# A change to a kernel

A Trainium2 kernel in raw Bass. Each change is traced through the code before it is run; then its result is given, and at the end why.

## The inputs

The reference program's inputs, by name, type and shape:

~~~text
x: float32 [3125, 128]
src: int32 [100000]
dst: int32 [100000]
edge_type_200: int32 [100000]
edge_weight1: float32 [100000, 1]
L0_gnn_V1: float32 [8, 128, 128]
L0_gnn_comp1: float32 [200, 8]
L0_gnn_loop1: float32 [128, 128]
L0_gnn_bias1: float32 [128]
L0_gnn_V2: float32 [8, 128, 128]
L0_gnn_comp2: float32 [200, 8]
L0_gnn_loop2: float32 [128, 128]
L0_gnn_bias2: float32 [128]
L1_gnn_W1: float32 [128, 128]
L1_gnn_b1: float32 [128]
L1_gnn_W2: float32 [128, 128]
L1_gnn_b2: float32 [128]
~~~

## The kernel

This version passes the check below. Parts that the changes do not touch are left out, as marked.

~~~python
from contextlib import ExitStack
import concourse.bass as bass
import numpy as np
from concourse import mybir
ALU = mybir.AluOpType
ACT = mybir.ActivationFunctionType
AX = mybir.AxisListType
F32, F16, BF16, I32 = mybir.dt.float32, mybir.dt.float16, mybir.dt.bfloat16, mybir.dt.int32
P = 128
N, D, E, R, NB = 3125, 128, 100000, 200, 8
GROUPS = -(-N // P)
LAST_ROWS = N - (GROUPS - 1) * P
# ... lines 13 to 18 left out
PASS = 7
PASSES = 3
# ... lines 21 to 28 left out
CARRIED_SLABS, FIRST_CARRIED, CARRIED_BLOCKS = 2, 16, 24
FIRST_TILES = 16
CHUNK = 8
SLOTS_RING = 8
RING = SLOTS_RING * CHUNK
CHUNKS = TILES // CHUNK
CPG = 4
NODES = P // CPG
SRC_BLOCKS = GROUPS
# ... lines 38 to 42 left out
KEYS = SRC_BLOCKS * TW
HALF = CHUNK // 2
HALVES = CHUNKS * 2
HALF_MAX_AT = 13
HN = HALF_MAX_AT + TW
PE_ROW = CHUNK + 2
HALF_ROW = HALF + 1
# ... lines 50 to 57 stand in the diff
COEF_RING = 8
ET = 8
ET_CHUNKS = TILES // ET
RH = R // 2
TYPE_ROWS, TYPE_COLS = 125, E // 125
PAD_DST = 4000
EPS = 1e-5
def after(eng, sem, value):
    if isinstance(value, int) and value <= 0:
        return
    eng.wait_ge(sem, value)
def quad_slabs(q):
    return min(QUAD, GROUPS - q * QUAD) if isinstance(q, int) else QUAD
def is_group(g, number):
    return isinstance(g, int) and g == number
class Chain:
    def __init__(self, eng, sem, base=0):
        self.eng, self.sem, self.at, self.count = eng, sem, base, 0
# ... lines 76 to 92 left out
def prepare(nc, io, t):
    x, src, dst, norm = io["x"], io["src"], io["dst"], io["edge_weight1"]
    with ExitStack() as ctx:
        sb = lambda n, s, d: ctx.enter_context(nc.sbuf_tensor("pre_" + n, s, d))
        sem = lambda n: ctx.enter_context(nc.semaphore("pre_" + n))
        raw_src, raw_dst = sb("raw_src", [P, RAW, P], I32), sb("raw_dst", [P, RAW, P], I32)
# ... lines 99 to 116 left out
        ps = lambda n: ctx.enter_context(nc.psum_tensor("pre_" + n, [P, 512], F32))
# ... lines 118 to 129 left out
        rows = (E - full) // P
# ... lines 131 to 133 left out
        def edge_loads(eng, raw, flat_dram, done):
            eng.dma_start(raw[:, 0:RAW - 1, :], flat_dram[0:full].rearrange("(c q e) -> q c e", q=P, e=P)).then_inc(done, 16)
            eng.dma_start(raw[0:rows, RAW - 1, :], flat_dram[full:full + rows * P].rearrange("(q e) -> q e", e=P)).then_inc(done, 16)
            eng.dma_start(raw[rows:rows + 1, RAW - 1, 0:tail], flat_dram[full + rows * P:E].rearrange("(q e) -> q e", q=1)).then_inc(done, 16)
        @block.sync
        def _(sp):
# ... lines 140 to 150 left out
            for l, name in enumerate(("L0_gnn_comp1", "L0_gnn_comp2")):
                for h in range(2):
                    sp.dma_start(comp[:, h, l * NB:(l + 1) * NB], io[name][h * RH:(h + 1) * RH, :]).then_inc(comp_in, 16)
            for i, name in enumerate(("L0_gnn_V1", "L0_gnn_V2")):
                sp.dma_start(t.V[i][:, :, :], io[name].rearrange("b d o -> d b o")).then_inc(w_in, 16)
            for i, name in enumerate(("L0_gnn_loop1", "L0_gnn_loop2", "L1_gnn_W1", "L1_gnn_W2")):
                sp.dma_start(t.W[i][:, :], io[name]).then_inc(w_in, 16)
            for i, name in enumerate(("L0_gnn_bias1", "L0_gnn_bias2")):
                sp.dma_start(t.bias_row[i][:, :], io[name].rearrange("(a n) -> a n", a=1)).then_inc(w_in, 16)
            for i, name in enumerate(("L1_gnn_b1", "L1_gnn_b2")):
                sp.dma_start(t.bias_all[i][:, :], io[name].rearrange("(a n) -> a n", a=1).to_broadcast([P, D])).then_inc(w_in, 16)
            sp.dma_start(t.bias_col[:, :], io["L1_gnn_b1"].rearrange("(p a) -> p a", a=1)).then_inc(w_in, 16)
# ... lines 163 to 168 left out
        def _(act):
            act.wait_ge(pads_set, 4)
            edge_loads(act, raw_src, src, src_in)
            act.dma_start(raw_type[:, :], io["edge_type_200"].rearrange("(q e) -> q e", e=TYPE_COLS)).then_inc(type_in, 16)
# ... lines 173 to 187 left out
            for out, pair, done in ((t.dst, ps_dst, dst_t), (t.norm, ps_norm, norm_t)):
                act.wait_ge(done, 1)
                nc.scalar.activation(out[:, 0:4 * P], pair[0][:, :], ACT.Copy).then_inc(columns_kept, 1)
                nc.scalar.activation(out[:, 4 * P:TILES], pair[1][:, 0:TILES - 4 * P], ACT.Copy).then_inc(columns_kept, 1)
# ... lines 192 to 253 left out
        def _(dve):
# ... lines 255 to 282 left out
            v.tensor_tensor(diag[0][:, :, :], t.ident[:, :].unsqueeze(1).to_broadcast(cols),
                            t_min[:, :].unsqueeze(2).to_broadcast(cols), ALU.mult).then_inc(low_ready, 1)
# ... lines 285 to 288 left out
            v.tensor_tensor(diag[1][:, :, :], t.ident[:, :].unsqueeze(1).to_broadcast(cols),
                            t_max[:, :].unsqueeze(2).to_broadcast(cols), ALU.mult).then_inc(high_ready, 1)
# ... lines 291 to 378 left out
class Coefficients:
    def __init__(self, nc, io, t, ctx, name):
        self.nc, self.io, self.t = nc, io, t
        sem = lambda n: semaphore(nc, t, ctx, f"{name}_{n}")
        self.etype = ctx.enter_context(nc.sbuf_tensor(f"{name}_types", [RH, 2, ET * P], BF16))
        self.onehot = ctx.enter_context(nc.sbuf_tensor(f"{name}_onehot", [RH, 2, 2, ET * P], BF16))
        self.ps = ctx.enter_context(nc.psum_tensor(f"{name}_ps", [P, 512], F32))
# ... lines 386 to 388 left out
    def load(self, eng, m, s):
        after(eng, self.onehot_ready, m - 1)
        count = ET * P if not isinstance(m, int) else min(ET * P, E - m * ET * P)
        rows = self.t.types_dram.rearrange("(a n) -> a n", a=1)
# ... lines 393 to 420 left out
class Finish:
    def __init__(self, nc, t, ctx, name, layer, whole=True):
        self.nc, self.t, self.layer, self.in_chunks = nc, t, layer, not whole
        sb = lambda n, s, d: ctx.enter_context(nc.sbuf_tensor(f"{name}_{n}", s, d))
        sem = lambda n: semaphore(nc, t, ctx, f"{name}_{n}")
# ... lines 426 to 529 left out
    def dve_parts(self, dve, g):
        t, v, k = self.t, self.nc.vector, Chain(dve, self.chain, 8 * g + 4)
        after(dve, self.parts_kept, g if self.in_chunks else 2 * g)
# ... lines 533 to 541 left out
def relational_layer(nc, io, t, layer, rows_in, rows_out):
    name = f"rel{layer}"
    with ExitStack() as ctx:
        sb = lambda n, s, d: ctx.enter_context(nc.sbuf_tensor(f"{name}_{n}", s, d))
        sem = lambda n: semaphore(nc, t, ctx, f"{name}_{n}")
        ps = lambda n: ctx.enter_context(nc.psum_tensor(f"{name}_{n}", [P, 512], F32))
        idx = [sb(f"idx{i}", [P, n * CHUNK], I32) for i, n in enumerate((2, 2, 4))]
# ... lines 549 to 560 left out
        node_ids = t.ps_c[:, 384:384 + SRC_BLOCKS]
        if layer == 0:
            M = [sb(f"M{i}", [P, CHUNK, KEYS], BF16) for i in range(2)]
            lo = [sb(f"lo{i}", [P, CHUNK, P], BF16) for i in range(2)]
            A = [sb(f"A{i}", [P, SRC_BLOCKS, ZW], F16) for i in range(2)]
# ... lines 566 to 569 left out
            co = Coefficients(nc, io, t, ctx, name)
            sources, ps_p = 2, [ps("ps_p")]
        else:
            ps_early = t.carried[1]
            early_in, row_in = [sem(f"early_in{s}") for s in range(2)], sem("root_row_in")
            early_done, early_kept = sem("early_done"), sem("early_kept")
            root_row = sb("root_row", [P, QUAD * P], F32)
            roots, roots_t = t.norm[:, 5 * P:5 * P + GROUPS], t.norm[0:GROUPS, 0:P]
# ... lines 578 to 584 stand in the diff
        src_in = [sem(f"src_row_in{i}") for i in range(sources)]
        split_chain, split_done = sem("split_chain"), sem("split_done")
        pick_ready, picked, row_ready = sem("pick_ready"), sem("picked"), sem("row_ready")
        block = ctx.enter_context(nc.Block())
        AHEAD = 6
        LEAD = 4
# ... lines 591 to 595 left out
        def groups(eng, body):
            for g in range(4):
                loop[1] = g // 2
                body(g, g % 2)
            ends = (FIRST_EARLY, STATIC) if layer else (GROUPS - 3,)
            for begin, end in zip((4,) + ends, ends):
                loop[0] = begin
                with eng.Fori(begin // 2, end // 2) as pair:
                    loop[1] = pair
                    for parity in range(2):
                        body(pair * 2 + parity, parity)
            for g in range(ends[-1], GROUPS):
                loop[1] = g // 2
                body(g, g % 2)
        def chunks_of(g):
            return CHUNKS - (GROUPS - 1) * CPG if is_group(g, GROUPS - 1) else CPG
        def makes(g, j):
            return layer == 0 and not (isinstance(g, int) and g * CPG + j + AHEAD >= ET_CHUNKS)
        loop = [0, 0]
        def place(parity, j, ahead=0):
            e = parity * CPG + j + ahead
            return loop[1] * (SLOTS_RING + 1) + (e // SLOTS_RING * (SLOTS_RING + 1) + e % SLOTS_RING)
        def is_picked(c):
            return layer == 1 and not (isinstance(c, int) and c >= PICKED)
        def unit_of(g, j):
# ... lines 621 to 624 left out
            return g - FIRST_EARLY if loop[0] == FIRST_EARLY and j == 2 else None
        def blocks_of(u):
            first = u // QUADS * PASS if isinstance(u, int) else 0
            return first, first + PASS
        def bank(b, n):
            return b[:, 0:n * CN].rearrange("p (a n) -> p a n", n=CN)
        def half_bank(b):
# ... lines 632 to 643 stand in the diff
                odd = s % 2
                if late:
                    return PICKED // 2 * (CHUNK * 14 - 4 * odd) + (half - PICKED // 2) * (CHUNK * 16)
# ... lines 647 to 653 stand in the diff
            def stage(which, c):
                n = (2, 2, 4)[which] * CHUNK
                g_.tensor_copy(idx[which][:, :], t.idx[:, bass.ds(c * CHUNK, n)]).then_inc(idx_ready, 1)
            def half_way(c, m, s):
# ... lines 658 to 660 left out
                else:
                    before = (c + 1 - LEAD) + (c + 1 - LEAD) // SLOTS_RING if isinstance(c, int) else (c + 1 - LEAD) + (m + (s + 1 - LEAD) // SLOTS_RING)
                    hold(pool, picked, 2 * before + 2 if not (isinstance(c, int) and at + 2 > PICKED) else 2 * (PICKED + PICKED // SLOTS_RING))
            def chunk(m, s, is_end=False, late=False):
                c = m * SLOTS_RING + s
                hold(pool, edges_done, c - LEAD)
                landed = (ring_even, ring_odd)[s % 2]
                hold(pool, landed, landings(m * (SLOTS_RING // 2) + s // 2, s, late))
# ... lines 669 to 672 left out
                which, start = (s // 2, s % 2) if s < 4 else (2, s - 4)
                for i in range(gathers(s, late)):
                    if isinstance(c, int) and c * CHUNK + i >= GATHERED:
                        break
                    if i == HALF:
                        half_way(c, m, s)
                    n = start * CHUNK + i
                    g_.indirect_dma_start(ring[:, s * CHUNK + i, :], None, rows_in,
                                          bass.IndirectOffsetOnAxis(ap=idx[which][:, n:n + 1], axis=0)).then_inc(landed, 16)
            def ahead_of(c, h):
# ... lines 683 to 685 left out
                elif c == 3:
                    hold(pool, split_done, 4 + h)
                elif c >= 4 and h == 1:
                    hold(pool, picked, 2 * c - 4)
                elif c >= 4:
                    hold(pool, picked if c == 4 else edges_done, 2 if c == 4 else c - 4)
            for c in range(FIRST_TILES // CHUNK if layer == 0 else 0, SLOTS_RING):
                landed = (ring_even, ring_odd)[c % 2]
                hold(pool, landed, landings(c // 2, c))
                if c == SLOTS_RING - 2:
                    stage(0, SLOTS_RING)
                for i in range(c * CHUNK, c * CHUNK + (CHUNK if layer == 0 and c < 4 else gathers(c))):
                    if i % HALF == 0:
                        ahead_of(c, i // HALF % 2)
                    g_.indirect_dma_start(ring[:, i, :], None, rows_in, bass.IndirectOffsetOnAxis(ap=t.idx[:, i:i + 1], axis=0))\
                      .then_inc(landed, 16)
            rounds = CHUNKS // SLOTS_RING
            with pool.Fori(1, PICKED // SLOTS_RING if layer else rounds) as m:
                for s in range(SLOTS_RING):
                    chunk(m, s)
            if layer == 1:
                for s in range(SLOTS_RING):
                    chunk(PICKED // SLOTS_RING, s, late=True)
            for s in range(CHUNKS % SLOTS_RING):
                chunk(rounds, s, is_end=True, late=layer == 1)
        if layer == 0:
            @block.sync
# ... lines 713 to 724 stand in the diff
                def group(g, parity):
                    for j in range(chunks_of(g)):
                        if makes(g, j):
                            co.load(sp, g * CPG + (j + AHEAD), (j + AHEAD) % 4)
# ... lines 729 to 737 stand in the diff
                groups(sp, group)
                sp.wait_ge(a_kept, HALVES)
                store_slab(GROUPS - 1, (GROUPS - 1) % 2)
                sp.wait_ge(a_out, 16 * GROUPS)
        else:
            @block.sync
            def _(sp):
                def load_sources(c, s, freed):
                    after(sp, pick_ready, freed)
                    rows = io["src"].rearrange("(a n) -> a n", a=1)
                    sp.dma_start(src_row[s][:, :], rows[:, bass.ds(c * (CHUNK * P) + (CHUNK - 1) * P, P)].to_broadcast([P, P]))\
                      .then_inc(src_in[s], 16)
                def load_extra(c, freed):
                    after(sp, pick_ready, freed)
                    rows = io["src"].rearrange("(a n) -> a n", a=1)
                    sp.dma_start(extra_row[:, :], rows[:, bass.ds(c * (CHUNK * P) + (CHUNK - 2) * P, P)].to_broadcast([P, P]))\
                      .then_inc(extra_in, 16)
                def load_early(u, s):
                    b0, b1 = blocks_of(u)
# ... lines 757 to 759 left out
                    sp.dma_start(t.early_slots[s][:, 0:n, :, :].rearrange("p n b d -> p n (b d)"),
                                 t.A_dram[bass.ds(q * QUAD, n), :, b0 * P:b1 * P].rearrange("n p d -> p n d")).then_inc(early_in[s], 16)
                    if b0 == 0:
                        sp.wait_ge(early_kept, u + EARLY_BIAS)
                        sp.dma_start(root_row[:, 0:n * P], t.root_dram[bass.ds(q * QUAD, n), :].rearrange("(a n) d -> a (n d)", a=1).to_broadcast([P, n * P]))\
                          .then_inc(row_in, 16)
                def group(g, parity):
                    for j in range(chunks_of(g)):
                        c = g * CPG + j
                        if is_picked(c + (SOURCES - 1)):
                            freed = 0 if isinstance(c, int) and c == 0 else 2 * place(parity, j, -1) + 2
                            load_sources(c + (SOURCES - 1), (j + SOURCES - 1) % SOURCES, freed)
                        if parity == 0 and j == 2 and is_picked(c + (EXTRA - 2)):
                            load_extra(c + (EXTRA - 2), 2 * (SLOTS_RING + 1) * loop[1])
# ... lines 774 to 779 left out
                for k in range(SOURCES - 1):
                    load_sources(k, k, 0)
# ... lines 782 to 791 left out
        def _(dve):
# ... lines 793 to 801 left out
            def match_nodes(c, s):
                shape = [P, CHUNK, TW]
                v.tensor_tensor(match[s], t.rel[:, bass.ds(c * CHUNK, CHUNK)].unsqueeze(2).to_broadcast(shape),
                                nodes.unsqueeze(1).to_broadcast(shape), ALU.is_equal).then_inc(match_ready, 1)
            def build_lo(c, s):
                after(dve, m_free, c)
                shape = [P, CHUNK, P]
                v.tensor_tensor(lo[s][:, :, :], lows.unsqueeze(1).to_broadcast(shape),
                                t.src_lo[:, bass.ds(c * CHUNK, CHUNK)].unsqueeze(2).to_broadcast(shape), ALU.is_equal)
            def build_keys(c, s):
                shape = [P, CHUNK, KEYS]
                v.tensor_tensor(M[s][:, :, :], keys.unsqueeze(1).to_broadcast(shape),
                                t.key[:, bass.ds(c * CHUNK, CHUNK)].unsqueeze(2).to_broadcast(shape), ALU.is_equal).then_inc(m_ready, 1)
            def weigh(c, s, slot=0):
                after(dve, edges_done, c - 1)
# ... lines 817 to 821 left out
                v.tensor_tensor(C[s][:, :, :, :], match[s].unsqueeze(2).to_broadcast(shape),
                                t.coef[layer][:, bass.ds(first, CHUNK), :].unsqueeze(3).to_broadcast(shape), ALU.mult).then_inc(c_ready, 1)
            def split_rows(k, pieces):
                for g0 in (piece * SPLIT_GROUPS for piece in pieces):
                    part = lambda i: h_parts[:, g0:g0 + SPLIT_GROUPS, i, :]
# ... lines 827 to 832 left out
            def make_pick(k, s, turn, halves=(0, 1)):
                for h in halves:
                    b0, n = PICK_HALVES[h]
                    if h == 0:
                        dve.wait_ge(src_in[s], (turn + 1) * 16)
                    after(dve, picked, 2 * k + (h - 1))
                    shape = [P, n, P]
                    v.tensor_tensor(pick[:, b0:b0 + n, :], src_row[s][:, :].unsqueeze(1).to_broadcast(shape),
                                    node_ids[:, b0:b0 + n].unsqueeze(2).to_broadcast(shape), ALU.is_equal).then_inc(pick_ready, 1)
            def make_extra(k, turn, h):
# ... lines 843 to 849 stand in the diff
            def keep_picked(c, s, slot):
                dve.wait_ge(picked, 2 * c + 2)
                v.tensor_reduce(ring[:, slot, :], ps_p[s][:, 0:3 * P].rearrange("p (c n) -> p n c", c=3), AX.X, ALU.add)\
                 .then_inc(row_ready, 1)
            def keep_early(u):
# ... lines 855 to 865 left out
            def sum_degrees(q, parity):
                dve.wait_ge(a_kept, (q * CPG + (CPG + 1)) * 2 if not is_group(q, GROUPS - 1) else HALVES)
                after(dve, deg_done, q)
                v.tensor_reduce(deg_sum[:, :], A[parity][:, :, MARGIN:MARGIN + P].rearrange("p b n -> p n b"), AX.X, ALU.add).then_inc(deg_summed, 1)
            def fold_degrees(q, parity):
                dve.wait_ge(a_out, (q + 1) * 16)
                after(dve, deg_done, q)
                k = Chain(dve, deg_chain, 4 * q)
                blocks = lambda b0, b1: A[parity][:, b0:b1, MARGIN:MARGIN + P]
                for n in (12, 6, 3):
                    k.link(v.tensor_tensor(blocks(0, n), blocks(0, n), blocks(n, 2 * n), ALU.add))
                k.link(v.tensor_tensor(blocks(0, 2), blocks(0, 2), A[parity][:, 2:SRC_BLOCKS:SRC_BLOCKS - 3, MARGIN:MARGIN + P], ALU.add))
# ... lines 878 to 881 left out
            if layer == 1:
                dve.sem_inc(early_kept, EARLY_BIAS)
                v.tensor_scalar(roots, t.deg[:, :], 1.0, None, ALU.add).then_inc(plus_ready, 1)
                make_pick(0, 0, 0)
# ... lines 886 to 888 left out
                keep_picked(0, 0, CHUNK - 1)
                make_pick(1, 1, 0)
            def group(g, parity):
                is_first, is_last = is_group(g, 0), is_group(g, GROUPS - 1)
                for j in range(chunks_of(g) if layer == 0 or not is_last else 0):
# ... lines 894 to 896 left out
                    if layer == 0:
                        match_nodes(c, s)
                        build_lo(c, s)
                        weigh(c, s, parity * CPG + j)
# ... lines 901 to 916 stand in the diff
                        fin.dve_norm(dve, g - 1)
                    picks_on = layer == 1 and not (isinstance(c, int) and c + 2 >= PICKED)
                    extra_here = parity == 1 and j == 2 and is_picked(c + 1)
                    if extra_here:
                        make_extra(place(parity, j, 1) + 1, loop[1], 0)
                        keep_picked(place(parity, j, 1), 1 - s, EXTRA * CHUNK + CHUNK - 1)
                        make_extra(place(parity, j, 1) + 1, loop[1], 1)
                    if picks_on:
                        make_pick(place(parity, j, 2), (j + 2) % SOURCES, g + (j + 2) // SOURCES, (0,))
                    if extra_here:
                        keep_picked(place(parity, j, 1) + 1, s, EXTRA * CHUNK + CHUNK - 2)
                    elif is_picked(c + 1):
                        keep_picked(place(parity, j, 1), 1 - s, (parity * CPG + j + 1) % SLOTS_RING * CHUNK + CHUNK - 1)
                    if picks_on:
                        make_pick(place(parity, j, 2), (j + 2) % SOURCES, g + (j + 2) // SOURCES, (1,))
                    if layer == 1 and not (isinstance(c, int) and c + 1 >= CHUNKS):
                        match_nodes(c + 1, 1 - s)
                        weigh(c + 1, 1 - s)
                    if layer == 0 and not (isinstance(c, int) and c + AHEAD - 1 >= ET_CHUNKS):
# ... lines 936 to 943 stand in the diff
                    if begun is not None:
                        keep_early(begun)
            groups(dve, group)
            if layer == 0:
# ... lines 948 to 964 left out
        def _(pe):
            m_ = nc.tensor
# ... lines 967 to 971 left out
            def positions(words):
                w = [pe.snap(r, min_val=0, max_val=(1 << 23) - 1) for r in words]
                field = lambda k, shift, bits, top: ((w[k] // (1 << shift)) % (1 << bits)).with_bounds(min_val=0, max_val=top)
                at = [field(i // HALF, AT_BITS * (i % HALF), AT_BITS, HALF_MAX_AT if layer == 0 and i < HALF else MAX_AT) for i in range(CHUNK)]
                at += [field(h, EDGE_AT, 3, TW - 1) for h in range(2)]
                if layer == 0:
                    at += [field(2, HALF_BITS * i, HALF_BITS, HALF_MAX_AT) for i in range(HALF)] + [field(2, HALF_EDGE_AT, 3, TW - 1)]
# ... lines 979 to 984 left out
            def clear(b, cols):
                return m_.matmul(b[:, 0:cols], t.zero16[:, 0:P], t.zero16[:, 0:cols], start=True, stop=False)
            def early(u, s):
                b0, b1 = blocks_of(u)
                q = u % QUADS if isinstance(u, int) else u
                n = quad_slabs(q)
                pe.wait_ge(fin.parts_kept, b1)
# ... lines 992 to 1003 left out
            def sum_slab(c, s, at):
                keyed = lambda s, i: M[s][:, i, :].rearrange("p (a w) -> p a w", w=TW)
                half_at = (at[0:HALF], at[PE_ROW:PE_ROW + HALF])
                for h in range(2):
# ... lines 1008 to 1010 left out
                    if h == 0:
                        if not (isinstance(c, int) and c == 0):
                            ins = m_.matmul(into[:, :, 0:1], lo[1 - s][:, CHUNK - 1, :], keyed(1 - s, CHUNK - 1)[:, :, bass.ds(at[CHUNK + 1], 1)],
# ... lines 1014 to 1016 left out
                    else:
                        m_.matmul(into[:, :, 0:1], lo[s][:, HALF - 1, :], keyed(s, HALF - 1)[:, :, bass.ds(at[PE_ROW + HALF], 1)],
                                  start=False, stop=False)
                    for i in range(HALF):
                        ins = m_.matmul(into[:, :, bass.ds(half_at[h][i], TW)], lo[s][:, h * HALF + i, :], keyed(s, h * HALF + i),
                                        start=False, stop=(i == HALF - 1))
# ... lines 1023 to 1026 left out
            def sum_edges(g, c, j, at):
# ... lines 1028 to 1031 left out
                late = layer == 1 and isinstance(c, int) and c >= PICKED
                pe.wait_ge((ring_even, ring_odd)[s], landings(g * (CPG // 2) + (j // 2 + 1), ring_slot(g, j), late, ahead=1) - 16 * max(0, gathers(ring_slot(g, j), late) - n))
                pe.wait_ge(c_ready, c + 1)
                return s, n
            def next_bank(c, s):
                after(pe, zt_kept, c)
                return clear(ps_z[1 - s], NB * CN)
            def out(q, parity):
                pe.wait_ge(zt_kept, q * CPG + (CPG + 1) if not is_group(q, GROUPS - 1) else CHUNKS)
                fin.pe_out(pe, q, ZT[parity][:, :, MARGIN:MARGIN + P])
            def degrees(q):
                pe.wait_ge(deg_summed, q + 1)
                after(pe, deg_kept, q)
                pe.wait_ge(fin.h_new, min(q + 2, GROUPS) if isinstance(q, int) and q >= GROUPS - 2 else q + 1)
                m_.matmul(fin.ps_h[:, 2 * P:2 * P + 1], deg_sum[:, :], t.ones[:, 0:1], start=True, stop=True).then_inc(deg_done, 1)
            def turn(g):
                if layer == 0:
                    after(pe, deg_kept, g - 1 if is_group(g, GROUPS - 1) else g)
                    if is_group(g, GROUPS - 1):
                        pe.wait_ge(fin.h_new, g)
                fin.pe_turn(pe, g)
            def pick_rows(k, s, kept):
                after(pe, row_ready, kept)
                for h, (b0, n) in enumerate(PICK_HALVES):
                    pe.wait_ge(pick_ready, 2 * k + (h + 1))
                    for b in range(b0, b0 + n):
# ... lines 1058 to 1063 stand in the diff
                    if h == 0:
                        after(pe, row_ready, c)
                    pe.wait_ge(pick_ready, 2 * c + (h + 1))
                b0, b1 = PICK_SIXTHS[h][which]
                for b in range(b0, b1):
                    ins = m_.matmul(ps_p[0][:, 0:3 * P], pick[:, b, :], h_parts[:, b, :, :].rearrange("p c n -> p (c n)"),
                                    start=(b == 0), stop=(b == SRC_BLOCKS - 1))
                if which == 2:
                    ins.then_inc(picked, 1)
            clear(ps_z[0], NB * CN)
            if layer == 1:
                pe.sem_inc(early_done, EARLY_BIAS)
                pe.wait_ge(root_ready, 1)
                m_.transpose(ps_early[0:GROUPS, 0:P], roots, t.ident[:, :]).then_inc(roots_turned, 1)
# ... lines 1078 to 1080 left out
            def group(g, parity):
                is_first, is_last = is_group(g, 0), is_group(g, GROUPS - 1)
                for j in range(chunks_of(g) if layer == 0 or not is_last else 0):
                    c = g * CPG + j
                    turn_of[0] = parity
                    if layer == 1 and is_group(g, GROUPS - 2) and j == 3:
                        for k, r in enumerate(ends):
                            load_words(r, CHUNKS - 2 + k)
                    at = positions(regs[j % 2]) if layer == 0 else None
                    if layer == 0 and j == 1 and not is_first and not is_last:
                        out(g - 1, 1 - parity)
# ... lines 1092 to 1105 stand in the diff
                    if is_picked(c + 1):
                        k, e = place(parity, j, 1), (parity * CPG + j + 1) % SLOTS_RING
                        pick_rows(k, 1 - j % 2, k if e == 0 else (0 if isinstance(c, int) and c < 1 else k - (2 if e == 1 else 1)))
                        if e == EXTRA:
                            pick_rows(k + 1, j % 2, k)
                    if layer == 1:
                        load_words(regs[0], c)
                        at = positions(regs[0])
                    if layer == 1 and j == 0 and not (isinstance(g, int) and g < 2):
# ... lines 1115 to 1120 stand in the diff
                        if is_picked(c) and parity * CPG + j == EXTRA and i == CHUNK - 2:
# ... lines 1122 to 1131 stand in the diff
                    if not (isinstance(c, int) and c == CHUNKS - 1):
                        next_bank(c, s)
                        m_.matmul(bank(ps_z[1 - s], NB)[:, :, 0:1], ring[:, first + CHUNK - 1, :], C[s][:, CHUNK - 1, :, bass.ds(at[CHUNK], 1)],
                                  start=False, stop=False).then_inc(edges_done, 1)
                    if layer == 1 and j == 1 and not is_first and not is_last:
# ... lines 1137 to 1139 left out
                    if layer == 1 and j == 3 and not is_first:
# ... lines 1141 to 1150 left out
            if layer == 1:
                q, parity = GROUPS - 1, (GROUPS - 1) % 2
                places = [positions(end) for end in ends]
                def last_edges(j):
                    c, first = q * CPG + j, (parity * CPG + j) * CHUNK
                    s, n = sum_edges(q, c, j, places[j])
                    for i in range(n):
                        ins = m_.matmul(bank(ps_z[s], NB)[:, :, bass.ds(places[j][i], TW)], ring[:, first + i, :], C[s][:, i, :, :],
                                        start=False, stop=(i == n - 1))
                    ins.then_inc(z_done, 1)
                    if j == 0:
                        next_bank(c, s)
                        m_.matmul(bank(ps_z[1 - s], NB)[:, :, 0:1], ring[:, first + CHUNK - 1, :], C[s][:, CHUNK - 1, :, bass.ds(places[j][CHUNK], 1)],
                                  start=False, stop=False).then_inc(edges_done, 1)
                def last_blocks(k, b0, b1):
                    pe.wait_ge(t.last_in[k], 16)
                    pe.wait_ge(fin.parts_kept, b1)
                    if k == 1:
                        pe.wait_ge(early_kept, UNITS + EARLY_BIAS)
                    for b in range(b0, b1):
                        for part in range(3):
                            m_.matmul(t.carried[k][:, 0:QUAD * P], t.S[0][:, b, part, :], t.early_slots[(UNITS + k) % 2][:, 0:QUAD, b - PASSES * PASS, :],
# ... lines 1173 to 1190 left out
        def _(act):
# ... lines 1192 to 1230 left out
            def group(g, parity):
                is_first, is_last = is_group(g, 0), is_group(g, GROUPS - 1)
# ... lines 1233 to 1270 left out
def dense_hidden(nc, t):
    name = "gcn0"
    with ExitStack() as ctx:
        sem = lambda n: semaphore(nc, t, ctx, f"{name}_{n}")
        ps = lambda n: ctx.enter_context(nc.psum_tensor(f"{name}_{n}", [P, 512], F32))
# ... lines 1276 to 1294 left out
        def _(pe):
            m = nc.tensor
            def sum_blocks(q):
                n, b0 = quad_slabs(q), PASSES * PASS
# ... lines 1299 to 1316 left out
            def begin_next(s, b0, b1):
                pe.wait_ge(t.a_in[s], 16)
                pe.wait_ge(third_ready, b1 // QUAD)
# ... lines 1320 to 1345 left out
        def _(dve):
# ... lines 1347 to 1354 left out
            def third(q):
                dve.wait_ge(second_ready, q + 1)
                v.tensor_tensor(t.S[1][:, own(q), 2, :], by_slab(rest[q % 2], q), t.S[1][:, own(q), 1, :], ALU.subtract).then_inc(third_ready, 1)
            def scaled(q):
                dve.wait_ge(w_done, q + 1)
                v.tensor_tensor(t.HP[1][:, own(q), :], by_slab(ps_o[q % 2], q),
                                scale[:, own(q)].unsqueeze(2).to_broadcast([P, quad_slabs(q), P]), ALU.mult).then_inc(hp_ready, 1)
# ... lines 1362 to 1373 left out
def dense_last(nc, t, out):
    name = "gcn1"
    with ExitStack() as ctx:
        sb = lambda n, s, d: ctx.enter_context(nc.sbuf_tensor(f"{name}_{n}", s, d))
        sem = lambda n: semaphore(nc, t, ctx, f"{name}_{n}")
# ... lines 1379 to 1401 left out
        def _(pe):
            def group(g, s, m):
                pe.wait_ge(t.a_in[s], (m + 1) * 16)
                after(pe, tail.z_ready, g - (SLOTS - 1))
                b0 = CARRIED_BLOCKS if isinstance(g, int) and g < CARRIED_SLABS else 0
# ... lines 1407 to 1426 left out
class DenseTail:
    def __init__(self, nc, t, ctx, name, last):
        self.nc, self.t, self.last = nc, t, last
        sem = lambda n: semaphore(nc, t, ctx, f"{name}_{n}")
        self.z_ready, self.passed = sem("z_ready"), sem("waits_passed")
        self.layer = 1 if last else 0
        if not last:
            sb = lambda n, s, d: ctx.enter_context(nc.sbuf_tensor(f"{name}_{n}", s, d))
            ps = lambda n: ctx.enter_context(nc.psum_tensor(f"{name}_{n}", [P, 512], F32))
# ... lines 1436 to 1447 left out
        ins = self.scale_add(v, g, z, t.bias_all[self.layer][:, :])
# ... lines 1449 to 1464 left out
    def store(self, act, g, z, out, done):
        rows = LAST_ROWS if isinstance(g, int) and g == GROUPS - 1 else P
        self.hold(act, self.z_ready, g + 1)
        act.dma_start(out[bass.ds(g * P, rows), :], z[0:rows, :]).then_inc(done, 16)
# ... lines 1469 to 1531 left out
        sb = lambda n, s, d: ctx.enter_context(nc.sbuf_tensor(f"{name}_{n}", s, d))
        sem = lambda n: semaphore(nc, t, ctx, f"{name}_{n}")
        self.idx, self.rows = sb("idx", [P, 1], I32), sb("rows", [P, D], F32)
# ... lines 1535 to 1560 left out
def any_order_relational(nc, t, layer, rows_in, rows_out):
    name = f"any_rel{layer}"
    with ExitStack() as ctx:
        ps = lambda n: ctx.enter_context(nc.psum_tensor(f"{name}_{n}", [P, 512], F32))
# ... lines 1565 to 1575 left out
        def _(pe):
            m_ = nc.tensor
            pe.sem_inc(way.done, 1)
            with pe.Fori(0, GROUPS) as g:
                pe.wait_ge(fin.staged, g + 1)
                m_.transpose(fin.ps_h[:, 0:P], fin.h_stage[:, :], t.ident[:, :]).then_inc(fin.turned, 1)
# ... lines 1582 to 1640 left out
def any_order_gcn(nc, t, layer, rows_in, rows_out, out):
    name = f"any_gcn{layer}"
    last = layer == 1
    with ExitStack() as ctx:
# ... lines 1645 to 1658 left out
        def _(pe):
            pe.sem_inc(way.done, 1)
            def group(g):
                with pe.Fori(0, TILES) as tile:
# ... lines 1663 to 1665 left out
                    nc.tensor.matmul(ps_g[:, 0:P], way.match[:, :], way.rows[:, :], start=True, stop=True).then_inc(way.done, 1)
# ... lines 1667 to 1710 left out
def program(nc, io, out, force_slow=False):
# ... lines 1712 to 1714 left out
        sb = lambda n, s, d: ctx.enter_context(nc.sbuf_tensor(n, s, d))
# ... lines 1716 to 1787 left out
def kernel(**inputs):
# ... lines 1789 to 1793 left out
    arrays, io = {}, {}
    for name in _INS:
        a = _np.ascontiguousarray(inputs[name])
        arrays[f"in_{name}_dram"] = a
        io[name] = nc.dram_tensor(f"in_{name}_dram", a.shape, _mybir.dt.from_np(a.dtype), kind="ExternalInput").ap()
# ... lines 1799 to 1802 left out
~~~

## The check

Each version is built for the chip and then run in the instruction-level simulator with its race detector on. The run must end, and the outputs must be finite and agree with the reference within bounds. A version can fail by a data race, a semaphore race, a deadlock, NaN or inf, wrong values, a read of memory that it has not written, or a refusal by the build. The simulator fills memory that was never written with NaN and refuses most reads of bytes that still belong to an earlier tile.

## Change 1, to the kernel above

~~~diff
--- before.py
+++ after.py
@@ -50,8 +50,10 @@
 WORDS, AT_BITS, EDGE_AT, HALF_BITS, HALF_EDGE_AT = 4, 5, 20, 4, 16
 PICK_HALVES = ((0, 13), (13, 12))
 PICK_SIXTHS = (((0, 5), (5, 9), (9, 13)), ((13, 17), (17, 21), (21, 25)))
+PICK_QUARTERS = ((0, 7), (7, 13), (13, 19), (19, 25))
 PICKED = 22 * CPG
 EXTRA = SLOTS_RING - 1
+THIRD = SLOTS_RING - 2
 SOURCES = 4
 SPLIT_GROUPS = 5
 FIRST_PICK, END_PICK = CPG + 1, CHUNKS - 2
@@ -578,7 +580,7 @@
             plus_ready, root_ready, roots_turned, roots_kept, roots_out = (sem(n) for n in ("plus_ready", "root_ready", "roots_turned", "roots_kept", "roots_out"))
             sources, ps_p = SOURCES, [ps("ps_p0"), t.carried[0]]
             fin.ps_last = ps_p[PICKED % 2]
-            extra_row, extra_in = sb("extra_row", [P, P], I32), sem("extra_row_in")
+        extra_row, extra_in = sb("extra_row", [P, P], I32), sem("extra_row_in")
         src_row, pick = [sb(f"src_row{i}", [P, P], I32) for i in range(sources)], sb("pick", [P, SRC_BLOCKS, P], BF16)
         h_parts = sb("h_parts", [P, SRC_BLOCKS, 3, P], BF16)
         h_rest = t.dst[:, 0:SPLIT_GROUPS * P].rearrange("p (g n) -> p g n", n=P)
@@ -632,12 +634,17 @@
             return b[:, 0:SRC_BLOCKS * HN].rearrange("p (a n) -> p a n", n=HN)
         def first_picks(c):
             return isinstance(c, int) and FIRST_PICK <= c < END_PICK and c % 2 == 1
-        def number(g, j):
-            return 2 * g - 2 + j // 2
+        def number(g, j, parity, pair):
+            return 2 * g - 2 + j // 2 + pair + (1 if parity == 1 and j == 3 else 0)
+        def nearby(g, j, parity, by):
+            parity, pair = (parity + by) % 2, loop[1] + (parity + by) // 2
+            return number(g + by, j, parity, pair)
+        def is_third(parity, j):
+            return layer == 0 and parity == 1 and j == 2
         def gathers(s, late=False):
             if layer == 1 and s == EXTRA and not late:
                 return CHUNK - 2
-            return CHUNK if late else CHUNK - (1 if layer == 1 else s % 2)
+            return CHUNK if late else CHUNK - (1 if layer == 1 or s == THIRD else s % 2)
         def landings(half, s, late=False, ahead=0):
             if layer == 1:
                 begun = (s // 2 + ahead) % (SLOTS_RING // 2)
@@ -647,7 +654,7 @@
                 return half * (CHUNK * 14 - 4 * odd) + 4 * odd * begun
             if layer == 0 and s % 2 == 1:
                 return half * (CHUNK * 16) if isinstance(half, int) and half < 3 else half * (gathers(s) * 16) + 2 * 16
-            return half * (gathers(s) * 16)
+            return half * (CHUNK * 16 - 4) + 4 * ((s // 2 + ahead) % (SLOTS_RING // 2))
         @block.gpsimd
         def _(pool):
             g_ = nc.gpsimd
@@ -713,12 +720,17 @@
             def _(sp):
                 for m in range(AHEAD):
                     co.load(sp, m, m % 4)
-                def load_sources(g, j):
-                    k, s = number(g + 1, j), j // 2
-                    after(sp, pick_ready, 2 * k - 2)
+                def load_sources(g, j, before):
+                    s = j // 2
+                    after(sp, pick_ready, before)
                     rows = io["src"].rearrange("(a n) -> a n", a=1)
                     sp.dma_start(src_row[s][:, :], rows[:, bass.ds((g * CPG + (CPG + j)) * (CHUNK * P) + (CHUNK - 1) * P, P)].to_broadcast([P, P]))\
                       .then_inc(src_in[s], 16)
+                def load_third(g, before):
+                    after(sp, pick_ready, before)
+                    rows = io["src"].rearrange("(a n) -> a n", a=1)
+                    sp.dma_start(extra_row[:, :], rows[:, bass.ds((g * CPG + 2) * (CHUNK * P) + (CHUNK - 1) * P, P)].to_broadcast([P, P]))\
+                      .then_inc(extra_in, 16)
                 def store_slab(q, parity):
                     sp.dma_start(t.A_dram[bass.ds(q, 1), :, :].rearrange("a p (b n) -> (a p) b n", n=P),
                                  A[parity][:, :, MARGIN:MARGIN + P]).then_inc(a_out, 16)
@@ -729,9 +741,13 @@
                         if j % 2 == 0 and not is_group(g, 0):
                             behind = (g, 1) if j == 2 else (g - 1, 3)
                             if not (isinstance(g, int) and not first_picks((behind[0] + 1) * CPG + behind[1])):
-                                load_sources(*behind)
+                                k = nearby(g, behind[1], parity, 0 if j == 2 else -1)
+                                load_sources(*behind, 0 if is_group(behind[0], 0) else 2 * k + 2)
+                            if parity == 0 and j == 0 and not is_group(g, GROUPS - 1):
+                                load_third(g + 1, 2 * nearby(g, 3, parity, -1) + 2)
                         if is_group(g, 0) and j == 2:
-                            load_sources(0, 1)
+                            load_sources(0, 1, 0)
+                            load_third(1, 0)
                         if j == (0 if is_group(g, GROUPS - 1) else 3) and not is_group(g, 0):
                             sp.wait_ge(a_kept, (g * CPG + 1) * 2)
                             store_slab(g - 1, 1 - parity)
@@ -843,7 +859,7 @@
                 b0, n = PICK_HALVES[h]
                 if h == 0:
                     dve.wait_ge(extra_in, (turn + 1) * 16)
-                dve.wait_ge(picked, 2 * k + (h - 1))
+                after(dve, picked, 2 * k + (h - 1))
                 shape = [P, n, P]
                 v.tensor_tensor(pick[:, b0:b0 + n, :], extra_row[:, :].unsqueeze(1).to_broadcast(shape),
                                 node_ids[:, b0:b0 + n].unsqueeze(2).to_broadcast(shape), ALU.is_equal).then_inc(pick_ready, 1)
@@ -901,16 +917,25 @@
                         build_keys(c, s)
                         if is_first and j < 3:
                             split_rows(split_chains, ((0, 1), (2, 3), (4,))[j])
+                        third = nearby(g, 2, parity, 0)
                         if j % 2 == 0:
-                            behind = (g, 1) if j == 2 else (g - 1, 3)
                             if not (isinstance(g, int) and not first_picks(c - 1)):
-                                keep_picked(number(*behind), 0, (parity * CPG + j - 1) % SLOTS_RING * CHUNK + CHUNK - 1)
-                            if not (isinstance(g, int) and not first_picks(c + 1)):
-                                make_pick(number(g, j + 1), j // 2, g - 1, (1,))
+                                behind = nearby(g, 1, parity, 0) if j == 2 else nearby(g, 3, parity, -1)
+                                keep_picked(behind, 0, (parity * CPG + j - 1) % SLOTS_RING * CHUNK + CHUNK - 1)
+                            if is_third(parity, j):
+                                make_extra(third, loop[1], 1)
+                            elif not (isinstance(g, int) and not first_picks(c + 1)):
+                                make_pick(nearby(g, j + 1, parity, 0), j // 2, g - 1, (1,))
+                        elif parity == 1 and j == 1:
+                            make_extra(third, loop[1], 0)
+                        elif parity == 1:
+                            keep_picked(third, 0, THIRD * CHUNK + CHUNK - 1)
+                            make_pick(nearby(g, 3, parity, 0), 1, g - 1, (1,))
+                        elif j == 1:
+                            if not (isinstance(g, int) and not first_picks(c + 2)):
+                                make_pick(nearby(g, 3, parity, 0), 1, g - 1, (0,))
                         else:
-                            ahead = (g, 3) if j == 1 else (g + 1, 1)
-                            if not (isinstance(g, int) and not first_picks(c + 2)):
-                                make_pick(number(*ahead), ahead[1] // 2, ahead[0] - 1, (0,))
+                            make_pick(nearby(g, 1, parity, 1), 0, g, (0,))
                     if layer == 1 and j == 2 and not is_first:
                         fin.dve_x(dve, g - 1)
                     if layer == 1 and j == 3 and not is_first:
@@ -936,8 +961,12 @@
                         co.scale(dve, c + (AHEAD - 1), (parity * CPG + j + AHEAD - 1) % COEF_RING)
                     if layer == 0 and j == 2 and not is_first:
                         fold_degrees(g - 1, 1 - parity)
+                    if is_third(parity, j):
+                        make_pick(nearby(g, 3, parity, 0), 1, g - 1, (0,))
                     if layer == 0 and j == 3 and not is_first:
                         keep_deg(g - 1)
+                        if parity == 1 and not is_group(g, GROUPS - 2):
+                            make_pick(nearby(g, 1, parity, 1), 0, g, (0,))
                     if layer == 1 and j == 0 and not (isinstance(g, int) and g < 2):
                         fin.dve_parts(dve, g - 2)
                     begun = unit_of(g, j - 1) if j else (unit_of(g - 1, CPG - 1) if isinstance(g, int) else None)
@@ -1058,6 +1087,17 @@
                         ins = m_.matmul(ps_p[s][:, 0:3 * P], pick[:, b, :], h_parts[:, b, :, :].rearrange("p c n -> p (c n)"),
                                         start=(b == 0), stop=(b == SRC_BLOCKS - 1))
                     ins.then_inc(picked, 1)
+            def pick_quarter(c, which):
+                b0, b1 = PICK_QUARTERS[which]
+                if which == 0:
+                    after(pe, row_ready, c)
+                if which % 2 == 0:
+                    pe.wait_ge(pick_ready, 2 * c + (1 + which // 2))
+                for b in range(b0, b1):
+                    ins = m_.matmul(ps_p[0][:, 0:3 * P], pick[:, b, :], h_parts[:, b, :, :].rearrange("p c n -> p (c n)"),
+                                    start=(b == 0), stop=(b == SRC_BLOCKS - 1))
+                if which % 2:
+                    ins.then_inc(picked, 1)
             def pick_sixth(c, k, which):
                 h = k % 2
                 if which == 0:
@@ -1092,14 +1132,19 @@
                     if layer == 0:
                         sum_slab(c, j % 2, at)
                     picks_here = layer == 0 and not (isinstance(g, int) and not first_picks(c if j % 2 else c + 1))
-                    nth = number(g, j // 2 * 2 + 1)
-                    if picks_here:
+                    quarters = picks_here and parity == 1 and j >= 2
+                    nth = nearby(g, j if quarters else j // 2 * 2 + 1, parity, 0) if picks_here else None
+                    if quarters:
+                        pick_quarter(nth, 0)
+                    elif picks_here:
                         if is_group(g, 1) and j == 0:
                             pe.wait_ge(split_done, GROUPS // SPLIT_GROUPS)
                         pick_sixth(nth, j, 0)
                     if makes(g, j):
                         co.multiply(pe, c + AHEAD, j % 2)
-                    if picks_here:
+                    if quarters:
+                        pick_quarter(nth, 1)
+                    elif picks_here:
                         pick_sixth(nth, j, 1)
                     if layer == 0 and not (isinstance(c, int) and c == CHUNKS - 1):
                         load_words(regs[1 - j % 2], c + 1)
@@ -1115,6 +1160,8 @@
                         fin.pe_w1(pe, g - 2)
                     if layer == 0 and j == 3 and not is_first:
                         degrees(g - 1)
+                    if quarters:
+                        pick_quarter(nth, 2)
                     s, n = sum_edges(g, c, j, at)
                     first = (parity * CPG + j) * CHUNK
                     for i in range(n):
@@ -1122,10 +1169,12 @@
                             pe.wait_ge(row_ready, place(parity, j) + 2)
                         if is_picked(c) and i == CHUNK - 1:
                             pe.wait_ge(row_ready, place(parity, j) + 1)
-                        if picks_here and i == HALF:
+                        if quarters and i == HALF:
+                            pick_quarter(nth, 3)
+                        elif picks_here and i == HALF:
                             pick_sixth(nth, j, 2)
-                        if layer == 0 and i == CHUNK - 1 and j % 2 == 1 and not (isinstance(c, int) and not first_picks(c)):
-                            pe.wait_ge(row_ready, number(g, j) + 1)
+                        if picks_here and i == CHUNK - 1 and (j % 2 == 1 or quarters):
+                            pe.wait_ge(row_ready, nth + 1)
                         ins = m_.matmul(bank(ps_z[s], NB)[:, :, bass.ds(at[i], TW)], ring[:, first + i, :], C[s][:, i, :, :],
                                         start=False, stop=(i == n - 1))
                     ins.then_inc(z_done, 1)
~~~

### Trace

1. Hunks in order.
- Constants: `PICK_QUARTERS`, `THIRD` = 6.
- `extra_row`, `extra_in` now exist in layer 0 too: 128 × 4 = 512 bytes per partition.
- `number`, `nearby`, `is_third`: new pick numbering; `gathers(6)` becomes 7 in layer 0; a new even-slot formula in `landings`.
- SP: `load_sources` takes its `pick_ready` value; `load_third` fills `extra_row`.
- `make_extra`: `wait_ge` becomes `after`.
- DVE: new order of `make_pick`, `make_extra`, `keep_picked`, touching `pick`, `ps_p[0]`, ring slot 55.
- PE: `pick_quarter` into `ps_p[0]`, and the `row_ready` wait.

2. Numbering. E = 100000 gives 782 tiles; `chunks_of` and `last_edges` imply CHUNKS = 24·4 + 2 = 98, so END_PICK = 96 and rounds = 12. With pair = g//2: group 1 has j1 = 0, j2 = 1, j3 = 2; group 2 has j1 = 3, j3 = 4; group 3 has 5, 6, 7; group 23 has 55, 56, 57. The sequence is gapless. `nearby` with by = −1, parity 0 gives (−1)//2 = −1 and parity 1: for g = 2, j = 3 that is 0 + 1 + 0 + 1 = 2, correct. With by = 1, parity 1, g = 1: 2 + 0 + 1 = 3, correct.

3. `ring_even` counts. Pool waits `landings(m*4 + s//2, s)` = half·124 + 4·(s//2). Even slots gather 8, 8, 8, 7 tiles, 496 per round. Round m gives 496m, +128, +256, +384, matching the increments issued before each chunk. In the prologue c = 6 gathers 7; c = 0 is skipped by FIRST_TILES and its credit is in lines left out, where the old formula also counted 128. PE uses `ahead=1`: c = 6 gives half = 2 + 2 = 4, 496 + 4·0 = 496; c = 4 gives half 3, 372 + 12 = 384; c = 0 gives 124 + 4 = 128. The subtraction for c = 6 is 16·max(0, 7 − 8) = 0. For c = 96, half = 49, 6076 + 4 = 6080 = 12·496 + 128. The counts agree.

4. `half_way` in the ring loop still fires, since i = HALF = 4 < 7. Its layer-0 branch is left out, as are lines 669 to 672. `ahead_of` waits `picked` ≥ 2c − 4, for example 10 at c = 7. That needs pick 4, made at c = 11, whose `sum_edges` at c = 7 needs those gathers. Does layer 0 deadlock here? Under the old numbering `picked` = 10 also meant pick 4, at c = 13, so such a wait in layer 0 would have hung the passing kernel. The branch head at 683 to 685 is left out; the change only makes `picked` rise earlier.

5. DVE order of picks. g0 j3: pick 0 h0. g1 j0: pick 0 h1. j1: extra(1) h0. j2: keep 0, extra(1) h1, later pick 2 h0. j3: keep 1, pick 2 h1, later pick 3 h0. g2 j0: keep 2, pick 3 h1. j1: pick 4 h0. j2: keep 3, pick 4 h1. j3: pick 5 h0. `pick_ready` rises in order 2k + h + 1, and keeps run in order of k. At the end g = 23 skips the next pick by `is_group(g, GROUPS - 2)`; g = 24, j0 keeps 57 (c − 1 = 95), and makes none, as 97 and 98 are not picks. For g = 22 j3 the unguarded `make_pick` is pick 55, chunk 93, valid. At g = 0, j1, `first_picks(3)` is false.

6. Does DVE overwrite a half of `pick` that PE still reads? h0 of pick k waits `picked` ≥ 2k − 1, h1 waits ≥ 2k. Quarters 0 and 1 cover blocks 0 to 12 with the increment on quarter 1's last matmul; quarters 2 and 3 cover 13 to 24. The Trainium skill, "TensorE: Matmul & The Clock Gate", states that matmuls complete in program order, so one increment covers the half.

7. `ps_p[0]` reuse. Quarter 0 of pick k carries `start=(b == 0)` after `row_ready` ≥ k, so keep k − 1 has read the bank. `keep_picked` waits `picked` ≥ 2k + 2. PE and DVE never meet in the bank.

8. Deadlock between PE and DVE, group 1. PE j0 does pick 0 first half (`picked` 1), j1 the second (2), then waits `row_ready` ≥ 1 before the last tile of c = 5. DVE gives keep 0 at j2 after `build_lo(6)` (`m_free` ≥ 6, from `sum_slab(5)`, earlier on PE) and `weigh(6)` (`edges_done` ≥ 5, from c = 4). PE j2 then needs `pick_ready` 3 and 4, issued by DVE j1 and DVE j2 after `picked` 1 and 2. PE gives `picked` 3 and 4, then waits `row_ready` ≥ 2. DVE reaches keep 1 at j3 after the late pick 2 h0 (`picked` ≥ 3, met), `build_lo(7)` (`sum_slab(6)` done) and `weigh(7)` (`edges_done` ≥ 6, from c = 5). At j3 quarter 2 needs pick 2 h1, issued right after keep 1. The late pick 3 h0 needs `picked` ≥ 5, quarter 1 of PE j3, which comes after `sum_slab(7)`, `row_ready` ≥ 2, `pick_ready` 5 and `co.multiply`; `co.scale(c + 5)` needs a multiply PE issued one chunk earlier. `keep_deg(g-1)` waits on `degrees`, which sits before quarter 2 and follows `fold_degrees` at DVE j2. No cycle forms.

9. Source rows on SP. `load_sources((g,1))` at j2 loads chunk (g+1, 1) into `src_row[0]` after `pick_ready` ≥ 2k + 2 with k = number(g,1), the previous reader, fully made. For behind = (0,3), at g = 1 j0, the wait is 0, a first write; `nearby` there gives a value that is unused. `load_third(3)` at g = 2 waits 2·2 + 2 = 6, past extra(1)'s reads at counts 3 and 4. Chunk index (g+1)·4 + 2 = 14, ring slot 6, tile 7, the one not gathered. `extra_in` is waited at (pair + 1)·16, one DMA in flight; the last load is at g = 22.

10. Can SP stall DVE? At g = 2 j0 SP waits `pick_ready` ≥ 6 (DVE g1 j3). At j2 it waits for pick (g,1) h1, DVE j0. The load of (g+1,1) is needed by DVE at g j3; for g = 1 it waits count 2. SP's `a_kept` wait at j3 of g − 1 comes from PE's slab of earlier chunks. `fold_degrees(g-1)` at DVE j2 waits `a_out` ≥ 16g; SP stores slab g − 1 only at j3, after j2's wait on DVE j0 and `load_sources`, none needing DVE j2. It closes.

11. Ring slot 55. DVE writes it at g j3; its previous reader was PE at chunk c − 8, including the carry matmul with `edges_done`. DVE has passed `weigh(7)`'s `edges_done` ≥ c, later than that. PE reads it after `row_ready` ≥ nth + 1 at i = 7, and the carry follows. Pool no longer writes it.

12. In `make_extra`, `after` skips only non-positive values. Layer 1 takes `gathers` = 7 at s = 6 as before and returns early from `landings`. `split_done` is waited at g = 1 j0 before any pick.

13. No printed line shows a fault. The riskiest new access is the DVE write of slot 55, closed by `weigh`'s `edges_done` wait and PE's `pe.wait_ge(row_ready, nth + 1)`. Remaining risk lies in SBUF space, whose total cannot be formed, and in register use within loops. A pass is forecast.

Verdict before the run: it passes the check (chance of passing: 72 in 100).

### Result

The version passed the check. It also gave the right result on a Trainium2 chip.

## Why change 1 passed

A near version deadlocked:

~~~text
DeadlockException: Deadlock detected!
simulate(): machine quiescent with 5 timeline(s) still parked — deadlock:
  The program has branches, so an instruction said to be still to come may never run.
  Core 0: DVE is stuck at I-2546 (EventSemaphore, just before kernel.py:856): rel0_src_row_in1 (Sem180) is 368 and must be >= 384. Everything found on this core that adds to it has run; SP I-1355 (DMACopy, kernel.py:727) is the last in program order.
[cut]
~~~

From that version to this one:

~~~diff
--- before.py
+++ after.py
@@ -933,5 +933,5 @@
                             make_pick(nearby(g, 3, parity, 0), 1, g - 1, (1,))
                         elif j == 1:
-                            if not is_first:
+                            if not (isinstance(g, int) and not first_picks(c + 2)):
                                 make_pick(nearby(g, 3, parity, 0), 1, g - 1, (0,))
                         else:
~~~

The change splits the old single `make_pick` branch for odd `j` into four, and each branch must stop where SP stops loading source rows. The weakest one is `elif j == 1:` with parity 0, which also runs in the last group, g = 24, chunks 96 and 97.

The rule comes from the code: `make_pick` waits for `src_in[s]` ≥ `(turn + 1) * 16`, and SP calls `load_sources` only where `first_picks` holds, that is below `END_PICK` = 96. SP fills `src_row[1]` at j = 0 of groups 1 to 23: 23 × 16 = 368. At g = 24 it skips the load, since chunk 99 is no pick.

The line `if not (isinstance(g, int) and not first_picks(c + 2)):` keeps DVE in step: at c = 97, `first_picks(99)` is false. The near version's `if not is_first:` excludes only g = 0, so DVE called `make_pick` with turn `g - 1` = 23 and waited for 24 × 16 = 384. The message shows exactly that: `rel0_src_row_in1` is 368, must be >= 384, and everything that adds to it has run. The near version on a chip: not run.

The trace in hindsight. Step 5 decided it: at g = 24 DVE makes no pick, though it cited chunks 97 and 98; the guard at j = 1 tests `first_picks(99)`, and `src_in[1]` was not counted. Step 4's numbers hold: pick 4 is group 2, j = 3, so `picked` reaches 10 at c = 11, and under the old numbering `number(3, 1)` = 4 put it at c = 13. Steps 2, 3, 4, 8 and 10 rested on left-out lines. The result settles SBUF space, loop registers and `ahead_of`.

To carry over. When one guarded branch is split into several, run each new branch through the first and the last, shorter group, and count the loads that raise each semaphore against the highest value waited for.
